# A change to a kernel

A Trainium2 kernel in raw Bass. Each change is traced through the code before it is run; then its result is given, and at the end why.

## The inputs

From the reference program:

~~~python
kernel_name = 'mk_gnn_resnorm_d4_gnn_r8_8b0f88'
~~~

The reference program's inputs, by name, type and shape:

~~~text
x: float32 [12500, 32]
src: int32 [212500]
dst: int32 [212500]
edge_attr_3: float32 [212500, 3]
L0_gnn_W1: float32 [32, 64]
L0_gnn_b1: float32 [64]
L0_gnn_W2: float32 [64, 64]
L0_gnn_b2: float32 [64]
L0_gnn_W3: float32 [64, 64]
L0_gnn_b3: float32 [64]
L0_gnn_W4: float32 [64, 32]
L0_gnn_b4: float32 [32]
L2_gnn_W1: float32 [64, 32, 32]
L2_gnn_R1: float32 [32, 32]
L2_gnn_b1: float32 [32]
L2_gnn_g1: float32 [32]
L2_gnn_be1: float32 [32]
L2_gnn_W2: float32 [64, 32, 32]
L2_gnn_R2: float32 [32, 32]
L2_gnn_b2: float32 [32]
L2_gnn_g2: float32 [32]
L2_gnn_be2: float32 [32]
L2_gnn_W3: float32 [64, 32, 32]
L2_gnn_R3: float32 [32, 32]
L2_gnn_b3: float32 [32]
L2_gnn_g3: float32 [32]
L2_gnn_be3: float32 [32]
L3_gnn_w: float32 [4, 32, 32]
L3_gnn_fc_w: float32 [1, 64]
L3_gnn_fc_b: float32 [1]
L3_gnn_bias: float32 [32]
~~~

## The kernel

This version passes the check below. Parts that the changes do not touch are left out, as marked.

~~~python
from contextlib import ExitStack
import concourse.bass as bass
from concourse import mybir
F32 = mybir.dt.float32
BF16 = mybir.dt.bfloat16
F16 = mybir.dt.float16
I32 = mybir.dt.int32
ALU = mybir.AluOpType
ACT = mybir.ActivationFunctionType
AX = mybir.AxisListType
P = 128
N = 12500
# ... lines 13 to 17 left out
E = 212500
G = 16
TW = 12
GW = 144
SUB = 4
SUBS = G // SUB
ET = 1664
RING = 4
TURNS = ET // (RING * G)
HALVES = RING * TURNS
WIN = P
# ... lines 29 to 34 left out
LINEAR = ["gin1", "gin2", "gcn1", "gcn2"]
LW = 12
DT = 832
DENSE = {"gin1": 416, "gin2": 640, "gcn1": DT, "gcn2": DT}
UNIT = {"gin1": 32, "gin2": 40, "gcn1": 32, "gcn2": 32}
NEAR_TURNS = {"gin1": 13, "gin2": 8, "gcn1": 13, "gcn2": 13}
# ... lines 41 to 46 stand in the diff
NCH = 9
CODES = NCH * HIS * LW
GROUP = NCH * HIS * LW * OCT
KS = 4
K12 = KS * KS
BASIS = KS + K12
STARTS = (0, 352, 704, 1056, 1408)
SIZES = (384, 384, 384, 384, 256)
MOST = max(SIZES)
SEAM = 8
HEADS = 4
SCAL = 2 * HEADS
# ... lines 59 to 61 left out
assert ET * P >= E and NT % BT == 0 and BLOCKS % 2 == 0 and ET % P == 0 and HALVES * G == ET
# ... lines 63 to 68 left out
class Signal:
    WAY = ["close"]
    def __init__(self, sem, plan, lead=0, wide=None):
        self.sem, self.lead = sem, lead
        self.plans = {"close": plan, "wide": plan if wide is None else wide}
        self.bases = {}
        for way, events in self.plans.items():
            n, self.bases[way] = 0, {}
            for phase in events:
# ... lines 78 to 82 left out
    def events(self, phase):
        return self.plan[phase]
    def done(self, phase, k):
        return k + (self.bases[self.WAY[0]][phase] + self.lead + 1)
def build(nc, x, src_tile, dst_tile, dst_base, half_base, src_row, dst_ext, attr_tile, gW1, gb1, gW2, gb2, gW3, gb3,
          gW4, gb4, sW, sR, sb_, sg, sbe, aw, fc_w, fc_b, abias, out):
    ctx = ExitStack()
    with ctx:
# ... lines 91 to 97 left out
        basis_d = nc.dram_tensor("basis_d", [P, ET * BASIS], F32).ap()
# ... lines 99 to 110 left out
        nodes = sb("nodes", [P, SCAL * ET])
# ... lines 112 to 114 left out
        tb_h = nodes[:, tb_at:tb_at + NT * HID].rearrange("p (t c) -> p t c", c=HID)
        tb = nodes[:, tb_at:tb_at + NT * C].rearrange("p (t c) -> p t c", c=C)
        tb_att = nodes[:, tb_at:tb_at + NT * L3ROW].rearrange("p (t c) -> p t c", c=L3ROW)
        tilech = nodes[:, :].rearrange("p (c t) -> p c t", c=SCAL)
# ... lines 119 to 129 left out
        staged_counts = nodes[:, 0:GROUP].bitcast(BF16).rearrange("p (s n) -> p s n", s=2)
        code_i = nodes[:, 0:CODES].bitcast(I32)
        src_hi = nodes[:, CODES:CODES + DT]
        x_left = nodes[:, 0:NT * C].rearrange("p (t c) -> p t c", c=C)
        code_at = GROUP
        code_oh = nodes[:, code_at:code_at + 2 * CODES].bitcast(BF16).rearrange("p (s n) -> p s n", s=4)
        code_at += 2 * CODES
        lo_oh = nodes[:, code_at:code_at + SUB * P].bitcast(BF16).rearrange("p (s t n) -> p s t n", s=2, n=P)
        code_at += SUB * P
        code_iota = nodes[:, code_at:code_at + CODES // 2].bitcast(F16)
        def piece(p, r):
            n = UNIT[p] // OCT * (GROUP // NCH)
            if p == "gin1":
                return pieces1[:, r * n // 2:(r + 1) * n // 2].bitcast(BF16).rearrange("p (g n) -> p g n", n=GROUP // NCH)
            return nodes[:, r * n // 2:(r + 1) * n // 2].bitcast(BF16).rearrange("p (g n) -> p g n", n=GROUP // NCH)
        tile_of = [nodes[:, b * SCAL * MOST:(b + 1) * SCAL * MOST].rearrange("p (c t) -> p c t", c=SCAL) for b in range(2)]
# ... lines 146 to 154 stand in the diff
        self_row, own_row, dst_f = (xc_flat[:, free_at + j * MOST:free_at + (j + 1) * MOST] for j in range(3))
        assert free_at + 3 * MOST <= NT * C
        work = sb("work", [P, 11144])
# ... lines 158 to 163 left out
        bs = carve(2 * G * BASIS).rearrange("p (h t k) -> p h t k", h=2, k=BASIS)
# ... lines 165 to 171 left out
        mom = carve(2 * K12 * (GW + TW)).rearrange("p (h k n) -> p h k n", h=2, k=K12)
        vb = carve(SUB * K12 * TW).rearrange("p (s k j) -> p s k j", s=SUB, k=K12)
        at[0] = fork
        oh_half = carve(2 * G * GW).rearrange("p (h t j) -> p h t j", h=2, j=GW)
# ... lines 176 to 178 left out
        near_half = carve(2 * G * GW).rearrange("p (h t j) -> p h t j", h=2, j=GW)
        weighed = carve(SUBS * SUB * P).rearrange("p (s t n) -> p s t n", s=SUBS, n=P)
        after_row = carve(MOST)
# ... lines 182 to 212 left out
        attr = sb("attr", [P, 2, G, 3])
        hat = sb("hat", [P, G, 3, KS])
        bas = sb("bas", [P, 2, G, BASIS])
# ... lines 216 to 219 left out
        iota_f = sb("iota_f", [P, GW])
# ... lines 221 to 255 left out
        penr = sb("penr", [SCAL, P])
        carry = sb("carry", [SCAL, P + 1])
        init = sb("init", [P, SCAL])
# ... lines 259 to 264 stand in the diff
        every = {p: subs for p in AGGREGATES}
        made_u = {p: subs for p in SPLINE + ["apply"]}
        chunked = sum(SIZES) // G
# ... lines 268 to 270 left out
        added = Signal(sem("added"), {p: SUB * near_subs[p] for p in LINEAR}, lead=2 * SUB,
# ... lines 272 to 290 left out
        piece_used = Signal(sem("piece_used"), {p: units[p] * NCH for p in UNIT}, lead=3, wide={})
# ... lines 292 to 303 left out
        tiles_turned_ps, tiles_turned = sem("tiles_turned_ps"), sem("tiles_turned")
# ... lines 305 to 311 left out
        attr_in = [sem("attr_in0"), sem("attr_in1")]
        bas_ready = Signal(sem("bas_ready"), {"gin1": halves}, lead=2)
        turn_chain = sem("turn_chain")
        bas_out = [sem("bas_out0"), sem("bas_out1")]
# ... lines 316 to 351 left out
        LEADS = {"pe": [sums_ready, ut_ps, z_ready, mom_ps, agg_ps, out_ps, turned_ps, proj_ps, cturn_ps],
                 "dve": [added, u_ready, y_ready, v_ready, mom_added, agg_added, bas_ready, out_done, proj_done,
# ... lines 354 to 378 left out
        def piece_uses(p, r):
            return sum(c % PIECES[p] == r for c in range(NCH)) * units[p] if p == "gin1" else (
                units[p] * NCH // PIECES[p] if r < PIECES[p] else 0)
        def pieces_before(p):
# ... lines 383 to 390 stand in the diff
            hpt = near_halves(p) // NEAR_TURNS[p]
            steps, left = [], [(j, s) for j in range(hpt) for s in range(SUBS)]
            for c in range(UPT * NCH):
                upto = (c + 1) * hpt * SUBS // (UPT * NCH)
                steps.append((divmod(c, NCH), [left.pop(0) for _ in range(upto - (hpt * SUBS - len(left)))]))
            return hpt, steps
        def hold(eng, name, s, value):
            eng.wait_ge(s, value)
            eng.sem_inc(held[name], 1)
# ... lines 400 to 406 left out
        def flat(bank, n, rows_=P):
            return ps[0:rows_, bank:bank + -(-n // 512), :].rearrange("p b n -> p (b n)")[:, 0:n]
        STORES = ["gin2", "gcn1", "gcn2", "sp1", "sp2", "sp3", "collect"]
        LOADS = [
            (w1[0:C, :], gW1), (w1[C + 1:2 * C + 1, :], gW1), (w1[2 * C + 1:SPLIT1, :], gW1), (w2[:, :], gW2), (w3[0:HID, :], gW3), (w3[HID:2 * HID, :], gW3), (w4[:, :], gW4),
            (b1c[:, :], gb1.unsqueeze(1)), (b2c[:, :], gb2.unsqueeze(1)), (b3c[:, :], gb3.unsqueeze(1)),
            (b4r[:, :], gb4.partition_broadcast(P)),
            (wh[:, :], aw.rearrange("h f o -> (h f) o")),
            (fcr[:, :, :].rearrange("p s o -> p (s o)"), fc_w.broadcast_to([P, 2 * C])),
            (fcb[:, :], fc_b.partition_broadcast(P)), (abr[:, :], abias.partition_broadcast(P)),
        ]
        for q, t in enumerate(STARTS[1:]):
            LOADS.append((seam_i[:, q:q + 1], dst_base[:, t + SEAM:t + SEAM + 1].broadcast_to([P, 1])))
# ... lines 420 to 430 left out
        def _(sp):
            sp.dma_start(xn[:, :, :], x.rearrange("(t p) c -> p t c", p=P)).then_inc(xload, 16)
            for dst, src in ((target.bitcast(I32), dst_tile), (first_target.bitcast(I32), dst_base.broadcast_to([P, ET])),
# ... lines 434 to 440 left out
            def index_loads(p, close=True):
                near, ring = close and p in UNIT, ring_of(p, close)
                turns, hpt = (NEAR_TURNS[p], near_halves(p) // NEAR_TURNS[p]) if near else (TURNS, RING)
                first = DENSE[p] if near else 0
                if near and p == "gin1":
                    def load_idx(i, j):
                        r, use = j % ring, (hpt // ring) * i + j // ring
                        if not (isinstance(use, int) and use == 0):
                            sp.wait_ge(gathered[p][r], use * (16 * G))
                        sp.dma_start(idx[:, r, :],
# ... lines 451 to 462 stand in the diff
                        turn_(i, hpt)
                    turn_(turns - 1, hpt - ring)
                    return
                with sp.Fori(0, turns) as i:
                    for j in range(hpt):
                        k, r, h = hpt * i + j, j % ring, j % 2
                        tile0 = k * G + first
                        use = (hpt // ring) * i + j // ring
# ... lines 471 to 473 left out
                        if p == "gin1":
                            sp.wait_ge(bas_ready.sem, bas_ready.done(p, k - 2))
                            sp.dma_start(attr[:, h, :, :].rearrange("p t d -> p (t d)"),
                                         attr_tile[:, bass.ds(tile0 * 3, G * 3)]).then_inc(attr_in[h], 16)
                        if p in SPLINE:
# ... lines 479 to 482 left out
                            sp.dma_start(bs[:, h, :, :].rearrange("p t k -> p (t k)"),
                                         basis_d[:, bass.ds(tile0 * BASIS, G * BASIS)]).then_inc(basis_in[h], 16)
# ... lines 485 to 497 left out
            def load_rows(q, j):
                first, n, before = chunk_halves(q)
# ... lines 500 to 504 left out
            def collect_in_chunks():
                sp.dma_start(xc_flat[:, 0:ET].bitcast(I32), dst_tile).then_inc(near_in, 16)
                sp.dma_start(xc_flat[:, ET:ET + HALVES].bitcast(I32),
                             half_base.broadcast_to([P, HALVES])).then_inc(near_in, 16)
                load_segments(0)
                for k in range(HALVES):
# ... lines 511 to 514 left out
                    for q in range(len(STARTS) - 1):
                        first, n, _ = chunk_halves(q)
# ... lines 517 to 523 left out
                for q_ in range(q):
                    first, n, _ = chunk_halves(q_)
# ... lines 526 to 532 left out
            def rest(close):
                index_loads("gin1", close)
                sp.wait_ge(counted, 1)
                sp.dma_start(cnt_d.unsqueeze(0), acc[C:C + 1, 0:NP]).then_inc(cnt_out, 16)
                sp.wait_ge(cnt_out, 16)
                sp.dma_start(cnt_rows[:, :], cnt_d.rearrange("(t p) -> t p", p=P)).then_inc(cnt_in, 16)
                for p in PASSES[1:-1]:
                    store_table(p)
                    if p == "sp1":
                        for h in range(2):
                            sp.wait_ge(bas_out[h], 16 * (HALVES // 2))
# ... lines 544 to 566 left out
        def _(pool):
# ... lines 568 to 571 left out
            pool.iota(iota_i[:, :], pattern=[[1, GW]], base=0, channel_multiplier=0).then_inc(consts, 1)
# ... lines 573 to 578 left out
            def gathers(p, close=True):
                near, ring = close and p in UNIT, ring_of(p, close)
                turns, hpt = (NEAR_TURNS[p], near_halves(p) // NEAR_TURNS[p]) if near else (TURNS, RING)
# ... lines 582 to 616 left out
        def _(pe):
# ... lines 618 to 623 left out
            def window_sums(p, k, h, s, rhs_row):
                g = SUBS * k + s
                pe.wait_ge(added.sem, added.done(p, SUB * (g - 2) + SUB - 1))
# ... lines 627 to 650 left out
            def edge_pass(p):
                with pe.Fori(0, TURNS) as i:
                    for r in range(RING):
# ... lines 654 to 666 left out
                        elif p == "apply":
# ... lines 668 to 670 left out
                        else:
                            hold(pe, "pe", gathered[p][r], (i + 1) * (16 * G))
                            for s in range(SUBS):
# ... lines 674 to 684 stand in the diff
                if b % SUB == 0:
                    hold(pe, "pe", lo_made.sem, lo_made.done("gin1", n // SUB))
                hold(pe, "pe", code_made.sem, code_made.done("gin1", n))
                pe.wait_ge(evicted.sem, evicted.done("gin1", n - 2))
# ... lines 689 to 693 left out
            def piece_product(p, c, r, landed, sides):
                groups = UNIT[p] // OCT
                hold(pe, "pe", piece_in[r], landed * 16)
                for hi in range(HIS):
# ... lines 698 to 700 left out
                    got = piece(p, r)[:, :, hi * OCT * LW:(hi + 1) * OCT * LW]
                    for part, m, bank, at_ in sides:
                        to = ps[0:m, bank, at_:at_ + UNIT[p] * LW].rearrange("p (g n) -> p g n", g=groups)
                        last = nc.tensor.matmul(to, part[:, t, 0:m], got, start=(t == 0), stop=(t == NT - 1))
                last.then_inc(piece_used.sem, 1)
            def near_gin1(p):
                hpt = near_halves(p) // NEAR_TURNS[p]
                def dense(unit, c):
                    if c == 0:
                        hold(pe, "pe", unit_added.sem, unit_added.done(p, adds[p] * unit - 1))
                    uses = (NCH + 1) // 2 if c % 2 == 0 else NCH // 2
                    piece_product(p, c, c % 2, unit * uses + (c // 2 + 1), [(parts1, SPLIT1, 7, 0)])
                def turn_(i, first=False):
                    for o in range(STEPS):
                        for x, (j, s) in enumerate(gin1_subs(o)):
                            k, h, r = hpt * i + j, j % 2, j % 3
                            if s == 0:
                                hold(pe, "pe", onehot_ready.sem, onehot_ready.done(p, k))
                                hold(pe, "pe", gathered[p][r], ((hpt // 3) * i + (j // 3 + 1)) * (16 * G))
# ... lines 720 to 735 stand in the diff
                pe.wait_ge(parts_ready, list(UNIT).index(p) + 1)
                with pe.Fori(0, NEAR_TURNS[p]) as i:
                    for c, ((u, ch), subs_) in enumerate(steps):
# ... lines 739 to 742 left out
                        piece_product(p, ch, r, (UPT * NCH // npr) * i + (c // npr + 1 + n_in[r]), sides)
                        for j, s in subs_:
                            k, h, rr = hpt * i + j, j % 2, j % RING
                            if s == 0:
                                hold(pe, "pe", onehot_ready.sem, onehot_ready.done(p, k))
                                hold(pe, "pe", gathered[p][rr], ((hpt // RING) * i + (j // RING + 1)) * (16 * G))
                            near_sums(p, k, h, s, lambda q: rows(p, rr)[:, s * SUB + q, 0:acc_rows(p)])
            def moments(p):
                l = SPLINE.index(p)
                def times_kernels(k, h, part):
# ... lines 753 to 756 left out
                    for kk in range(part * SUBS, (part + 1) * SUBS):
                        last = nc.tensor.matmul(ps[0:C, 4 + h, 0:GW], wk[:, l, kk, :], mom[:, 1 - h, kk, 0:GW],
# ... lines 759 to 761 left out
                with pe.Fori(0, HALVES // 2) as i:
# ... lines 763 to 777 left out
            def half_sums(p, q):
                first, n, before = chunk_halves(q)
                with pe.Fori(0, n // 2) as i:
                    for h in range(2):
# ... lines 782 to 784 left out
                        for t in range(G):
# ... lines 786 to 788 left out
                            last = nc.tensor.matmul(ps[:, 4 + h, 0:GW], weighed[:, s, t % SUB, :], near_half[:, h, t, :],
# ... lines 790 to 792 left out
            def turn_rows(q):
                first, halves_, _ = chunk_halves(q)
                n, b = SIZES[q], SIZES[q] // P
                hold(pe, "pe", scal_copied.sem, scal_copied.done("collect", first + halves_ - 1))
# ... lines 797 to 801 left out
                    for r in range(b):
                        last = nc.tensor.transpose(ps[:, c % 4, r * P:(r + 1) * P], by_block[:, r, :], ident[:, :])
                    last.then_inc(rows_turned_ps, 1)
# ... lines 805 to 812 stand in the diff
                for carry_in in (carry[:, 0:P], carry[:, 1:P + 1]) * 2:
                    answer(lambda: nc.tensor.transpose(ps[0:SCAL, 5, 0:P], car[:, :], ident[:, :]))
                    answer(lambda: nc.tensor.transpose(ps[0:SCAL, 5, P:2 * P], pen8[:, :], ident[:, :]))
                    answer(lambda: nc.tensor.transpose(ps[:, 6, 0:SCAL], carry_in, ident[0:SCAL, 0:SCAL]))
            def turn(name):
                proj = {"sp1": rw[:, 0, :], "sp2": rw[:, 1, :], "sp3": rw[:, 2, :], "collect": v8[:, :]}.get(name)
                with pe.Fori(0, BLOCKS // 2) as i:
# ... lines 820 to 842 left out
            def sums_complete(eng, name, p, close):
                if p in added.plan:
                    hold(eng, name, added.sem, added.done(p, added.events(p) - 1))
                if close and p in UNIT:
                    hold(eng, name, unit_added.sem, unit_added.done(p, unit_added.events(p) - 1))
                if p in agg_added.plan:
                    hold(eng, name, agg_added.sem, agg_added.done(p, agg_added.events(p) - 1))
            def node_phase(p, close):
# ... lines 851 to 853 left out
                def hidden_product(b):
                    hold(pe, "pe", hid_ready.sem, hid_ready.done(p, b - (1 if p == "gin1" else 2)))
                    weight, bank = (w1, 0) if p == "gin1" else (w3, 2 * (b % 2))
# ... lines 857 to 911 left out
                    pe.wait_ge(evicted.sem, evicted.done("gin1", DT - 1))
# ... lines 913 to 941 left out
        def _(act):
# ... lines 943 to 953 left out
            def turn(name):
                with act.Fori(0, BLOCKS // 2) as i:
                    for h in range(2):
# ... lines 957 to 963 left out
                        nc.scalar.activation(dst, src, ACT.Copy).then_inc(turned.sem, 1)
            def hidden(p):
                bias = {"gin1": b1c, "gin2": b3c}[p]
                def relu(b):
                    bank = 0 if p == "gin1" else 2 * (b % 2)
                    hold(act, "act", hid_ps.sem, hid_ps.done(p, b))
                    hold(act, "act", out_ps.sem, out_ps.done(p, b - 2))
                    nc.scalar.activation(hid[0:HID, b % 2, :], flat(bank, BN, HID), ACT.Relu,
# ... lines 972 to 982 left out
            def store_basis():
                with act.Fori(0, HALVES // 2) as i:
                    for h in range(2):
                        k = 2 * i + h
                        act.wait_ge(bas_ready.sem, bas_ready.done("gin1", k))
                        act.dma_start(basis_d[:, bass.ds(k * (G * BASIS), G * BASIS)],
                                      bas[:, h, :, :].rearrange("p t k -> p (t k)")).then_inc(bas_out[h], 16)
            def store_counts():
                def load_piece(unit, c):
                    before = NCH * unit + (c - (2 if c >= 2 else 2 * c + 1))
                    hold(act, "act", piece_used.sem, piece_used.done("gin1", before))
                    if c == 0:
                        for h in range(2):
# ... lines 996 to 1010 stand in the diff
                            out_ = staged_counts[:, h, :].rearrange("p (q m t w) -> p q m t w", q=3, t=OCT, w=LW)
# ... lines 1012 to 1026 stand in the diff
                    for c in range(UPT * NCH):
                        u, ch = divmod(c, NCH)
                        hold(act, "act", piece_used.sem, piece_used.done(p, UPT * NCH * i + (c - npr)))
# ... lines 1030 to 1032 left out
            def copy_turned_rows(p):
                with act.Fori(0, HALVES // 2) as i:
                    for h in range(2):
                        for s in range(SUBS):
# ... lines 1037 to 1039 left out
                            nc.scalar.activation(ut[:, s % 2, :, :].rearrange("p t n -> p (t n)"), ps[:, s % 2, :],
                                                 ACT.Copy).then_inc(ut_ready.sem, 1)
            def clear_moments(p):
                def clear(h):
                    return nc.scalar.activation(mom[:, h, :, :], zero[:, :].unsqueeze(2).broadcast_to([P, K12, GW + TW]), ACT.Copy)
                clear(1).then_inc(mom_zero.sem, 1)
                clear(0).then_inc(mom_zero.sem, 1)
                with act.Fori(0, HALVES // 2) as i:
# ... lines 1048 to 1051 left out
            def collect():
                with act.Fori(0, TURNS) as i:
                    for r in range(RING):
# ... lines 1055 to 1058 left out
                        nc.scalar.activation(tilech[:, :, bass.ds(k * G, G)],
                                             rows("collect", r)[:, :, C:L3ROW].rearrange("p t c -> p c t"),
                                             ACT.Copy).then_inc(scal_copied.sem, 1)
            def collect_in_chunks():
                def keep(k):
# ... lines 1064 to 1067 left out
                    for q in range(len(STARTS)):
                        first, n, _ = chunk_halves(q)
                        if first <= k < first + n:
                            to = tile_of[q % 2][:, :, (k - first) * G:(k - first + 1) * G]
                            last = nc.scalar.activation(to, rows("collect", r)[:, :, C:L3ROW].rearrange("p t c -> p c t"), ACT.Copy)
                    last.then_inc(scal_copied.sem, 1)
                def rows_out_of_ps(q):
                    n = SIZES[q]
                    for c in range(SCAL):
                        hold(act, "act", rows_turned_ps, SCAL * q + c + 1)
                        nc.scalar.activation(row_of[:, c * MOST:c * MOST + n], ps[:, c % 4, 0:n], ACT.Copy).then_inc(rows_turned, 1)
                def exponentials(q):
                    n = SIZES[q]
                    hold(act, "act", exp_asked, q + 1)
                    heads = row_of.rearrange("p (c e) -> p c e", e=MOST)[:, 0:HEADS, 0:n]
                    nc.scalar.activation(heads, heads, ACT.Exp).then_inc(exp_done, 1)
                def weights_out_of_ps(q):
                    n, b = SIZES[q], SIZES[q] // P
# ... lines 1086 to 1092 stand in the diff
                    for wait, job in ((0, rows_out_of_ps), (5, exponentials), (7, weights_out_of_ps)):
                        late.setdefault(min(done + wait, HALVES - 1), []).append((job, q))
                for k in range(HALVES):
# ... lines 1096 to 1098 left out
            def chunk_turns(name, n):
                with act.Fori(0, n // 2) as i:
                    for h in range(2):
# ... lines 1102 to 1106 left out
                        else:
                            src = src.rearrange("p (r q) -> p r q", r=RCH)
                            dst = nodes[:, bass.ds(c * ET, ET)].rearrange("p (q r) -> p r q", r=RCH)
                        nc.scalar.activation(dst, src, ACT.Copy).then_inc(cturned.sem, 1)
            act.wait_ge(ones_set, 1)
            nc.scalar.activation(warm[:, :], work[:, C:C + 1], ACT.Copy)
# ... lines 1113 to 1118 left out
            def rest(close):
# ... lines 1120 to 1125 left out
                if close:
                    for h in range(2):
                        act.wait_ge(counts_out[h], 16 * (1 + DT // OCT // 2))
# ... lines 1129 to 1155 left out
        def _(dve):
# ... lines 1157 to 1160 left out
            def link(ins):
                count[0] += 1
                ins.then_inc(chain, 1)
                dve.wait_ge(chain, count[0])
# ... lines 1165 to 1232 left out
            def node_phase(p, close):
                if p in added.plan:
                    dve.wait_ge(added.sem, added.done(p, added.events(p) - 1))
                if close and p in UNIT:
                    dve.wait_ge(unit_added.sem, unit_added.done(p, unit_added.events(p) - 1))
                if p in agg_added.plan:
                    dve.wait_ge(agg_added.sem, agg_added.done(p, agg_added.events(p) - 1))
# ... lines 1240 to 1268 left out
            def make_basis(tl, i, h):
# ... lines 1270 to 1281 left out
                v.tensor_tensor(bas[:, h, :, KS:].rearrange("p t (a b) -> p t a b", b=KS),
                                hat[:, :, 2, :].unsqueeze(3).broadcast_to([P, G, KS, KS]),
                                hat[:, :, 1, :].unsqueeze(2).broadcast_to([P, G, KS, KS]), ALU.mult).then_inc(bas_ready.sem, 1)
# ... lines 1285 to 1297 left out
            def add_windows(p, k, s, firsts):
                m, g = acc_rows(p), SUBS * k + s
                hold(dve, "dve", sums_ready.sem, sums_ready.done(p, g))
                for q in range(SUB):
                    window = acc[0:m, bass.ds(firsts[s * SUB + q], WIN)]
                    dve.wait_ge(added.sem, added.done(p, SUB * g + q - 1))
                    v.tensor_tensor(window, window, ps[0:m, 6 + s % 2, q * WIN:(q + 1) * WIN], ALU.add)\
                     .then_inc(added.sem, 1)
            def weight_rows(p, k, h, r, s, close=False):
# ... lines 1307 to 1316 left out
                v.tensor_tensor(u0[:, s % 2, :, :].rearrange("p t (a c) -> p t a c", c=C),
                                rows(p, r)[:, t0:t0 + SUB, 0:C].unsqueeze(2).broadcast_to([P, SUB, 4, C]),
                                wts.unsqueeze(3).broadcast_to([P, SUB, 4, C]), ALU.mult).then_inc(u_ready.sem, 1)
# ... lines 1320 to 1330 left out
            def edge_pass(p):
# ... lines 1332 to 1334 left out
                with dve.Fori(0, TURNS) as i:
                    tl = TurnLink(i, 4 * RING) if p == "gin1" else None
                    for r in range(RING):
# ... lines 1338 to 1354 left out
                        elif p == "apply":
# ... lines 1356 to 1371 left out
            def near_one_hots(p, k, h):
                hold(dve, "dve", sums_ready.sem, sums_ready.done(p, SUBS * (k - 2) + SUBS - 1))
                v.tensor_tensor(oh_near(p)[:, h, :, :], iota_f[:, 0:LW].unsqueeze(1).broadcast_to([P, G, LW]),
                                loc[:, bass.ds(k * G + DENSE[p], G)].unsqueeze(2).broadcast_to([P, G, LW]),
                                ALU.is_equal).then_inc(onehot_ready.sem, 1)
            def firsts_from(tile0, n):
                dve.load(regs[0:n], base[0:1, bass.ds(tile0, n)])
# ... lines 1379 to 1389 stand in the diff
                    hold(dve, "dve", built.sem, built.done("gin1", n - SUB - 1))
                    for q in range(SUB):
# ... lines 1392 to 1397 left out
            def near_gin1(p):
                hpt = near_halves(p) // NEAR_TURNS[p]
                tl_base = turn_base[0]
                def add_dense(unit, n_added):
                    dve.wait_ge(added.sem, added.done(p, n_added - 1))
                    add_unit(p, unit, [(SPLIT1, 7, 0)])
                    dve.wait_ge(unit_added.sem, unit_added.done(p, adds[p] * (unit + 1) - 1))
                def turn_(i, tl, first=False):
                    for o in range(STEPS):
                        n = OCT * (STEPS * i + o)
                        for b in range(4):
                            code_one_hots(n + b, b)
                        make_basis(tl, (STEPS // 2) * i + o // 2, o % 2)
                        for x, (j, s) in enumerate(gin1_subs(o)):
                            k = hpt * i + j
                            add_near(p, k, s, firsts_from(k * G + (s * SUB + DENSE[p]), SUB))
                            if s == 0:
                                near_one_hots(p, k + 1, (j + 1) % 2)
# ... lines 1416 to 1423 stand in the diff
                tl.close(1)
                with dve.Fori(1, NEAR_TURNS[p]) as i:
# ... lines 1426 to 1432 stand in the diff
                for t0 in (oct_ * OCT for oct_ in octs):
                    firsts = firsts_from(unit * UNIT[p] + t0, OCT)
                    for t in range(OCT):
                        for e, (m, bank, from_) in enumerate(sides):
                            n = adds[p] * unit + (t0 + t) * len(sides) + e
                            at_ = from_ + (t0 + t) * LW
                            window = acc[0:m, bass.ds(firsts[t], LW)]
                            dve.wait_ge(unit_added.sem, unit_added.done(p, n - 1))
                            v.tensor_tensor(window, window, ps[0:m, bank, at_:at_ + LW], ALU.add)\
                             .then_inc(unit_added.sem, 1)
            def near_pass(p):
                hpt, steps = near_plan(p)
                turns = NEAR_TURNS[p]
                def add_octs(unit, u, octs, n_added):
                    dve.wait_ge(added.sem, added.done(p, n_added - 1))
                    add_unit(p, unit, [(P, 2 * u, 0), (HID, 2 * u + 1, 0)] if p == "gin2" else [(3 * C, u, 0)], octs)
                    dve.wait_ge(unit_added.sem, unit_added.done(
                        p, adds[p] * unit + adds[p] // UNIT[p] * OCT * (octs[-1] + 1) - 1))
                def turn_(i, first=False):
                    n_added = 0
                    for (u, ch), subs_ in steps:
                        if 1 <= ch <= UNIT[p] // OCT and not (first and u == 0):
                            add_octs(UPT * i + (u - 1), (u - 1) % UPT, [ch - 1], SUB * (SUBS * hpt * i + n_added))
                        for j, s in subs_:
                            k = hpt * i + j
                            add_near(p, k, s, firsts_from(k * G + (s * SUB + DENSE[p]), SUB))
                            if s == 0:
                                near_one_hots(p, k + 1, (j + 1) % 2)
                            n_added += 1
# ... lines 1462 to 1483 left out
            def moments(p):
# ... lines 1485 to 1508 left out
                def add_aggregate(k, h):
                    first = dve.value_load(half_prev[0:1, bass.ds(k, 1)], min_val=0, max_val=N)
# ... lines 1511 to 1513 left out
                    v.tensor_tensor(to, to, ps[0:C, 4 + h, 0:GW], ALU.add).then_inc(agg_added.sem, 1)
                def turn_(i, last):
                    for r in range(RING):
                        k, h, after = RING * i + r, r % 2, (r + 1) % RING
                        more = not (last and r == RING - 1)
                        if more:
                            close_one_hots(k + 1, 1 - h)
                        dve.load(regs, offs[0:1, bass.ds(k * G, G)])
                        places = [dve.snap(r, min_val=0, max_val=GW - 1) for r in regs]
                        hold(dve, "dve", mom_zero.sem, mom_zero.done(p, k + 1))
                        for t in range(G):
                            add_moments(k, h, t, places[t])
                            pair = t + SUB - 1
                            if t % 2 == 1 and pair < G:
                                one_hot_basis(k, h, pair)
                            elif t % 2 == 1 and more:
                                one_hot_basis(k + 1, 1 - h, pair - G)
                            s = t // SUB
                            if t % SUB == SUB - 1 and s + 2 < SUBS:
                                weight_rows(p, k, h, r, s + 2, close=True)
                            elif t % SUB == SUB - 1 and more:
                                weight_rows(p, k + 1, 1 - h, after, s + 2 - SUBS, close=True)
                            if t == G - SUB - 2 and more:
                                rows_here(i + (r + 1) // RING, after)
                            if t == G - 2:
                                add_aggregate(k, h)
# ... lines 1540 to 1545 left out
                with dve.Fori(0, TURNS - 1) as i:
                    turn_(i, False)
                turn_(TURNS - 1, True)
                add_aggregate(HALVES, 0)
            def places_in_half():
                near = xc_flat[:, 0:ET].bitcast(I32)
                first_of = xc_flat[:, ET:ET + HALVES].bitcast(I32)
                by_half = (lambda a: a.rearrange("p (k t) -> p k t", t=G))
                dve.wait_ge(near_in, 32)
# ... lines 1555 to 1560 stand in the diff
                    m = j + before
                    hold(dve, "dve", sums_ready.sem, sums_ready.done(p, SUBS * m + SUBS - 1))
                    dve.wait_ge(agg_added.sem, agg_added.done(p, m - 1))
                    to = acc[:, bass.ds(to_node, GW)]
                    v.tensor_tensor(to, to, ps[:, 4 + h, 0:GW], ALU.add).then_inc(agg_added.sem, 1)
# ... lines 1566 to 1572 stand in the diff
                    for s in range(SUBS):
                        hold(dve, "dve", sums_ready.sem, sums_ready.done(p, SUBS * (m - 1) + s))
                        v.tensor_tensor(
                            weighed[:, s, :, :].rearrange("p t (a c) -> p t a c", c=C),
                            weigh_in[:, h, s * SUB:(s + 1) * SUB, 0:C].unsqueeze(2).broadcast_to([P, SUB, HEADS, C]),
                            weights[:, :, bass.ds(j * G + s * SUB, SUB)].rearrange("p h t -> p t h")
                            .unsqueeze(3).broadcast_to([P, SUB, HEADS, C]), ALU.mult).then_inc(u_ready.sem, 1)
                dve.wait_ge(tiles_turned, HEADS * (q + 1))
                weigh(0, 0, before // 2 + 1)
                with dve.Fori(0, n // 2 - 1) as i:
                    dve.load(regs[0:2], half_prev[0:1, bass.ds(2 * i + (first + 1), 2)])
# ... lines 1584 to 1587 left out
                dve.load(regs[0:2], half_prev[0:1, first + n - 1:first + n + 1])
# ... lines 1589 to 1592 left out
            def chunk_turns(name, n):
                with dve.Fori(0, n // 2) as i:
                    for h in range(2):
                        c = 2 * i + h
                        hold(dve, "dve", cturn_ps.sem, cturn_ps.done(name, c - 2))
                        if name == "rows":
                            src = nodes[:, bass.ds(c * ET, ET)].rearrange("p (q r) -> p r q", r=RCH)
# ... lines 1600 to 1709 left out
            first = by_half(first_target.bitcast(I32))[:, :, 0:1].broadcast_to([P, ET // G, G])
# ... lines 1711 to 1723 left out
            def rest(close):
# ... lines 1725 to 1730 left out
                if close:
# ... lines 1732 to 1740 left out
                    dve.wait_ge(unit_added.sem, unit_added.done("gin1", unit_added.events("gin1") - 1))
                    for h in range(2):
                        dve.wait_ge(counts_out[h], 16 * (1 + DT // OCT // 2))
                else:
                    edge_pass("gin1")
                dve.wait_ge(added.sem, added.done("gin1", added.events("gin1") - 1))
# ... lines 1747 to 1757 left out
                dve.wait_ge(fm_done.sem, fm_done.done("gin1", BLOCKS - 1))
# ... lines 1759 to 1822 left out
def kernel(x, src, dst, edge_attr_3, L0_gnn_W1, L0_gnn_b1, L0_gnn_W2, L0_gnn_b2, L0_gnn_W3, L0_gnn_b3, L0_gnn_W4,
# ... lines 1824 to 1826 left out
    import numpy as np
    import concourse.bacc as bacc
    from concourse.bass_utils import run_bass_kernel_spmd
    x, src, dst, attr = (np.asarray(a) for a in (x, src, dst, edge_attr_3))
# ... lines 1831 to 1837 stand in the diff
        "src_tile": src_pad.reshape(ET, P).T,
        "dst_tile": dst_pad.reshape(ET, P).T,
        "dst_base": dst_pad.reshape(ET, P)[:, 0].reshape(1, ET),
# ... lines 1841 to 1847 stand in the diff
        "sb1": L2_gnn_b1, "sb2": L2_gnn_b2, "sb3": L2_gnn_b3, "sg1": L2_gnn_g1, "sg2": L2_gnn_g2, "sg3": L2_gnn_g3,
        "sbe1": L2_gnn_be1, "sbe2": L2_gnn_be2, "sbe3": L2_gnn_be3,
        "aw": L3_gnn_w, "fc_w": L3_gnn_fc_w, "fc_b": L3_gnn_fc_b, "abias": L3_gnn_bias,
    }
    arrays = {f"in_{k}": np.ascontiguousarray(v) for k, v in arrays.items()}
    nc = bacc.Bacc("TRN2", target_bir_lowering=False, num_devices=1)
    ap = {k[3:]: nc.dram_tensor(k, a.shape, mybir.dt.from_np(a.dtype), kind="ExternalInput").ap() for k, a in arrays.items()}
# ... lines 1855 to 1861 left out
~~~

## The check

Each version is built for the chip and then run in the instruction-level simulator with its race detector on. The run must end, and the outputs must be finite and agree with the reference within bounds. A version can fail by a data race, a semaphore race, a deadlock, NaN or inf, wrong values, a read of memory that it has not written, or a refusal by the build. The simulator fills memory that was never written with NaN and refuses most reads of bytes that still belong to an earlier tile.

## Change 1, to the kernel above

~~~diff
--- before.py
+++ after.py
@@ -41,6 +41,7 @@
 UPT = 2
 PIECES = {"gin1": 2, "gin2": 2, "gcn1": 3, "gcn2": 3}
 STEPS = 8
+FIRST_DENSE = STEPS - 3
 SPLIT1 = 3 * C + 1
 OCT = 8
 HIS = 11
@@ -146,9 +147,7 @@
         seg_at = 2 * SCAL * MOST
         row_of = nodes[:, seg_at:seg_at + SCAL * MOST]
         seg_of = nodes[:, seg_at + SCAL * MOST:seg_at + (SCAL + HEADS) * MOST]
-        weights = nodes[:, seg_at + (SCAL + HEADS) * MOST:seg_at + (SCAL + 2 * HEADS) * MOST]\
-            .rearrange("p (c t) -> p c t", c=HEADS)
-        seg_at += (SCAL + 2 * HEADS) * MOST
+        seg_at += (SCAL + HEADS) * MOST
         dst_row, before_row = nodes[:, seg_at:seg_at + MOST], nodes[:, seg_at + MOST:seg_at + 2 * MOST]
         assert seg_at + 2 * MOST <= SCAL * ET
         free_at = ET + HALVES
@@ -259,6 +258,8 @@
         ps = ctx.enter_context(nc.psum_tensor("ps", [P, 8, 512], F32))
         oh_close = ps[:, 6, 0:2 * G * TW].rearrange("p (h t j) -> p h t j", h=2, j=TW)
         near_basis = ps[:, 7, 0:2 * G * KS].rearrange("p (h t k) -> p h t k", h=2, k=KS)
+        weights = ps[:, 1:4, :].rearrange("p b n -> p (b n)")[:, 0:HEADS * MOST].rearrange("p (c t) -> p c t", c=HEADS)
+        places = ps[:, 7, 0:GW]
         halves, subs = HALVES, HALVES * SUBS
         AGGREGATES = [p for p in PASSES if p != "collect"]
         near_subs = {p: near_halves(p) * SUBS for p in LINEAR}
@@ -383,8 +384,8 @@
             return [sum(piece_uses(q, r) for q in list(UNIT)[:list(UNIT).index(p)]) for r in range(3)]
         def gin1_subs(o):
             return [divmod(m, SUBS) for m in range(3 * o, 3 * o + 3)]
-        def sums_bank(p, s):
-            return 6 if p == "gin1" else 6 + s % 2
+        def sums_place(p, s):
+            return (6, 256 * (s % 2)) if p == "gin1" else (6 + s % 2, 0)
         def oh_near(p):
             return oh_near1 if p == "gin1" else oh_near2
         def near_plan(p):
@@ -451,12 +452,11 @@
                                      src_tile[:, bass.ds((hpt * i + j) * G + first, G)]).then_inc(idx_in[r], 16)
                     def turn_(i, ahead):
                         for o in range(STEPS):
-                            k, h = STEPS * i + o, o % 2
                             if o < ahead:
                                 load_idx(i, o + ring)
-                            sp.wait_ge(bas_ready.sem, bas_ready.done(p, k - 2))
-                            sp.dma_start(attr[:, h, :, :].rearrange("p t d -> p (t d)"),
-                                         attr_tile[:, bass.ds(k * (G * 3), G * 3)]).then_inc(attr_in[h], 16)
+                    for h in range(2):
+                        sp.dma_start(attr[:, h, :, :].rearrange("p t d -> p (t d)"),
+                                     attr_tile[:, h * G * 3:(h + 1) * G * 3]).then_inc(attr_in[h], 16)
                     for j in range(ring):
                         load_idx(0, j)
                     with sp.Fori(0, turns - 1) as i:
@@ -674,11 +674,11 @@
                                 window_sums(p, k, h, s, lambda q: rows(p, r)[:, s * SUB + q, 0:acc_rows(p)])
             def near_sums(p, k, h, s, row):
                 g = SUBS * k + s
-                bank = sums_bank(p, s)
-                pe.wait_ge(added.sem, added.done(p, SUB * (g - (1 if p == "gin1" else 2)) + SUB - 1))
+                bank, at_ = sums_place(p, s)
+                pe.wait_ge(added.sem, added.done(p, SUB * (g - 2) + SUB - 1))
                 for q in range(SUB):
                     m = acc_rows(p)
-                    last = nc.tensor.matmul(ps[0:m, bank, q * LW:(q + 1) * LW], row(q),
+                    last = nc.tensor.matmul(ps[0:m, bank, at_ + q * LW:at_ + (q + 1) * LW], row(q),
                                             oh_near(p)[:, h, s * SUB + q, :], start=True, stop=True)
                 last.then_inc(sums_ready.sem, 1)
             def build_counts(n, b):
@@ -720,16 +720,16 @@
                             near_sums(p, k, h, s, lambda q: rows(p, r)[:, s * SUB + q, 0:acc_rows(p)])
                             for b in range(3 * x, min(3 * x + 3, OCT)):
                                 build_counts(OCT * (STEPS * i + o) + b, b)
+                            if first and o >= FIRST_DENSE:
+                                dense(0, 3 * (o - FIRST_DENSE) + x)
                         if not first:
-                            dense(i - 1, o)
+                            dense(i, o)
                             if o == STEPS - 1:
-                                dense(i - 1, NCH - 1)
+                                dense(i, NCH - 1)
                 pe.wait_ge(parts_ready, 1)
                 turn_(0, first=True)
                 with pe.Fori(1, NEAR_TURNS[p]) as i:
                     turn_(i)
-                for c in range(NCH):
-                    dense(NEAR_TURNS[p] - 1, c)
             def near_pass(p):
                 hpt, steps = near_plan(p)
                 npr, n_in = PIECES[p], pieces_before(p)
@@ -805,8 +805,10 @@
             def turn_weights(q):
                 hold(pe, "pe", alpha_made, q + 1)
                 for c in range(HEADS):
+                    if c >= 2:
+                        hold(pe, "pe", tiles_turned, HEADS * q + c - 1)
                     for r in range(SIZES[q] // P):
-                        last = nc.tensor.transpose(ps[:, c, r * P:(r + 1) * P],
+                        last = nc.tensor.transpose(ps[:, 6 * (c % 2), r * P:(r + 1) * P],
                                                    row_of[:, c * MOST + r * P:c * MOST + (r + 1) * P], ident[:, :])
                     last.then_inc(tiles_turned_ps, 1)
             def carries():
@@ -996,15 +998,21 @@
                             act.wait_ge(counts_out[h], 32 * unit + 16 * 3)
                     act.dma_start(piece("gin1", c % 2),
                                   counts_d[bass.ds(unit * 4, 4), c, :, :].rearrange("g p n -> p g n")).then_inc(piece_in[c % 2], 16)
-                def turn_(i, first=False):
+                def turn_(i, first=False, last=False):
                     for o in range(STEPS):
                         k, h = STEPS * i + o, o % 2
                         if not first:
-                            load_piece(i - 1, o + 1)
-                        act.wait_ge(bas_ready.sem, bas_ready.done("gin1", k))
-                        act.dma_start(basis_d[:, bass.ds(k * (G * BASIS), G * BASIS)],
-                                      bas[:, h, :, :].rearrange("p t k -> p (t k)")).then_inc(bas_out[h], 16)
+                            load_piece(i, o + 1)
+                        elif o == FIRST_DENSE:
+                            load_piece(0, 0)
+                            load_piece(0, 1)
                         for b in range(OCT):
+                            if b == SUB + 1:
+                                act.wait_ge(bas_ready.sem, bas_ready.done("gin1", k))
+                                act.dma_start(basis_d[:, bass.ds(k * (G * BASIS), G * BASIS)],
+                                              bas[:, h, :, :].rearrange("p t k -> p (t k)")).then_inc(bas_out[h], 16)
+                                act.dma_start(attr[:, h, :, :].rearrange("p t d -> p (t d)"),
+                                              attr_tile[:, bass.ds((k + 2) * (G * 3), G * 3)]).then_inc(attr_in[h], 16)
                             hold(act, "act", built.sem, built.done("gin1", OCT * k + b))
                             if b == 0:
                                 hold(act, "act", counts_out[h], 16 * (STEPS // 2) * i + 16 * (o // 2 + 1))
@@ -1012,15 +1020,18 @@
                             nc.scalar.activation(out_[:, :, :, b, :],
                                                  ps[:, 3 * (b % 2):3 * (b % 2) + 3, 0:CODES // 3]
                                                  .rearrange("p q (m w) -> p q m w", w=LW), ACT.Copy).then_inc(evicted.sem, 1)
+                            c = 3 * (o - FIRST_DENSE) + (b // 3 if b < OCT - 1 else 2) + 2
+                            if first and o >= FIRST_DENSE and b in (2, 5, OCT - 1) and c < NCH:
+                                load_piece(0, c)
                         act.wait_ge(evicted.sem, evicted.done("gin1", OCT * k + OCT - 1))
                         act.dma_start(counts_d[bass.ds(k, 1), :, :, :].rearrange("g c p n -> p (g c) n"),
                                       staged_counts[:, h, :].rearrange("p (c n) -> p c n", c=NCH)).then_inc(counts_out[h], 16)
-                    load_piece(i, 0)
+                    if not last:
+                        load_piece(i + 1, 0)
                 turn_(0, first=True)
-                with act.Fori(1, NEAR_TURNS["gin1"]) as i:
+                with act.Fori(1, NEAR_TURNS["gin1"] - 1) as i:
                     turn_(i)
-                for c in range(1, NCH):
-                    load_piece(NEAR_TURNS["gin1"] - 1, c)
+                turn_(NEAR_TURNS["gin1"] - 1, last=True)
             def load_counts(p):
                 groups, npr = UNIT[p] // OCT, PIECES[p]
                 with act.Fori(0, NEAR_TURNS[p]) as i:
@@ -1086,7 +1097,8 @@
                     for c in range(HEADS):
                         hold(act, "act", tiles_turned_ps, HEADS * q + c + 1)
                         nc.scalar.activation(weights[:, c, 0:n].rearrange("p (q r) -> p r q", r=b),
-                                             ps[:, c, 0:n].rearrange("p (r q) -> p r q", r=b), ACT.Copy).then_inc(tiles_turned, 1)
+                                             ps[:, 6 * (c % 2), 0:n].rearrange("p (r q) -> p r q", r=b),
+                                             ACT.Copy).then_inc(tiles_turned, 1)
                 late = {}
                 for q in range(len(STARTS)):
                     done = sum(chunk_halves(q)[:2]) - 1
@@ -1379,11 +1391,12 @@
                 return [dve.snap(reg, min_val=0, max_val=N) for reg in regs[0:n]]
             def add_near(p, k, s, firsts):
                 m, g = acc_rows(p), SUBS * k + s
+                bank, at_ = sums_place(p, s)
                 hold(dve, "dve", sums_ready.sem, sums_ready.done(p, g))
                 for q in range(SUB):
                     window = acc[0:m, bass.ds(firsts[q], LW)]
                     dve.wait_ge(added.sem, added.done(p, SUB * g + q - 1))
-                    v.tensor_tensor(window, window, ps[0:m, sums_bank(p, s), q * LW:(q + 1) * LW], ALU.add)\
+                    v.tensor_tensor(window, window, ps[0:m, bank, at_ + q * LW:at_ + (q + 1) * LW], ALU.add)\
                      .then_inc(added.sem, 1)
             def code_one_hots(n, b):
                 if b % SUB == 0:
@@ -1416,8 +1429,7 @@
                             if x < 2:
                                 code_one_hots(n + 4 + 2 * x, 4 + 2 * x)
                                 code_one_hots(n + 5 + 2 * x, 5 + 2 * x)
-                    if not first:
-                        add_dense(i - 1, SUB * (SUBS * hpt * i + SUBS * hpt))
+                    add_dense(i, SUB * (SUBS * hpt * i + SUBS * hpt))
                 near_one_hots(p, 0, 0)
                 tl = TurnLink(0, 4 * STEPS)
                 turn_(0, tl, first=True)
@@ -1426,7 +1438,6 @@
                     tl = TurnLink(i - 1, 4 * STEPS)
                     turn_(i, tl)
                 tl.close(NEAR_TURNS[p] - 1)
-                add_dense(NEAR_TURNS[p] - 1, added.events(p))
             def add_unit(p, unit, sides, octs=None):
                 octs = range(UNIT[p] // OCT) if octs is None else octs
                 hold(dve, "dve", piece_used.sem, piece_used.done(p, NCH * unit + (NCH - 1)))
@@ -1555,6 +1566,7 @@
                 link(v.tensor_tensor(by_half(xc_flat[:, 0:ET]), by_half(near),
                                      first_of.unsqueeze(2).broadcast_to([P, HALVES, G]), ALU.subtract))
                 link(v.tensor_copy(seams[:, :], seam_i[:, :]))
+                link(v.tensor_copy(places, iota_f[:, :]))
             def half_sums(p, q):
                 first, n, before = chunk_halves(q)
                 def add_half(j, h, to_node):
@@ -1566,7 +1578,7 @@
                 def weigh(j, h, uses):
                     m = j + before
                     hold(dve, "dve", sums_ready.sem, sums_ready.done(p, SUBS * (m - 2) + SUBS - 1))
-                    v.tensor_tensor(near_half[:, h, :, :], iota_f[:, :].unsqueeze(1).broadcast_to([P, G, GW]),
+                    v.tensor_tensor(near_half[:, h, :, :], places.unsqueeze(1).broadcast_to([P, G, GW]),
                                     xc_flat[:, bass.ds((j + first) * G, G)].unsqueeze(2).broadcast_to([P, G, GW]),
                                     ALU.is_equal).then_inc(onehot_ready.sem, 1)
                     hold(dve, "dve", rows_in[h], uses * 16)
@@ -1831,7 +1843,7 @@
     x_pad = np.concatenate([x, np.zeros((NP - N, C), x.dtype)])
     pad = np.full(P * ET - E, N, src.dtype)
     src_pad, dst_pad = np.concatenate([src, pad]), np.concatenate([dst, pad])
-    attr_pad = np.concatenate([attr, np.zeros((P * ET - E, 3), attr.dtype)])
+    attr_pad = np.concatenate([attr, np.zeros((P * (ET + 2 * G) - E, 3), attr.dtype)])
     outside = np.full(1, -1, dst.dtype)
     arrays = {
         "x": x_pad,
@@ -1841,7 +1853,7 @@
         "half_base": dst_pad.reshape(ET // G, G * P)[:, 0].reshape(1, ET // G),
         "src_row": src_pad.reshape(P, ET),
         "dst_ext": np.concatenate([outside, dst_pad, outside]),
-        "attr_tile": attr_pad.reshape(ET, P, 3).transpose(1, 0, 2).reshape(P, ET * 3),
+        "attr_tile": attr_pad.reshape(ET + 2 * G, P, 3).transpose(1, 0, 2).reshape(P, (ET + 2 * G) * 3),
         "gW1": L0_gnn_W1, "gb1": L0_gnn_b1, "gW2": L0_gnn_W2, "gb2": L0_gnn_b2,
         "gW3": L0_gnn_W3, "gb3": L0_gnn_b3, "gW4": L0_gnn_W4, "gb4": L0_gnn_b4,
         "sW1": L2_gnn_W1, "sW2": L2_gnn_W2, "sW3": L2_gnn_W3, "sR1": L2_gnn_R1, "sR2": L2_gnn_R2, "sR3": L2_gnn_R3,
~~~

### Trace

1. Hunks in order.
   - `FIRST_DENSE = 5` is added.
   - `weights` leaves `nodes`; `seg_at` shrinks by HEADS*MOST.
   - `weights` becomes `ps` banks 1 to 3 (4*384 = 1536 columns), and `places` becomes `ps[:, 7, 0:144]`.
   - `sums_bank` becomes `sums_place`: for gin1, bank 6 at column 0 or 256.
   - SP loses the in-loop attr loads and gains two initial ones.
   - `near_sums` takes the offset and waits for g-2 in every pass.
   - PE runs `dense(i, o)` in turn i; unit 0 goes into steps 5 to 7 of turn 0, and the tail is removed.
   - `turn_weights` uses banks 0 and 6 with waits on `tiles_turned`.
   - ACT gains attr loads for k+2, new piece-load places and a last turn.
   - The ACT weight copy reads banks 0 and 6.
   - `add_near` takes the offset; `add_dense(i)` moves into its own turn.
   - `places` is copied and read in `weigh`.
   - The host pads attr by 2*G tiles.

2. Attr. SP fills `attr` h=0,1 with halves 0,1. ACT waits for `bas_ready.done("gin1", k)`, then loads k+2 into h=k%2. Basis k has consumed load k, so two loads never share `attr_in[h]` in flight. The last loads are k=103, so half 105: columns 105*48 to 106*48 = 5088 = (1664+32)*3, which the padded array holds. The two surplus loads land in `attr` after its last basis. Whether anything later waits on `attr_in` is in left-out lines. No bound is broken.

3. Can ACT's later basis wait lock up? At step k, ACT evicts b=0..4 and then waits for basis k. DVE makes codes 0..3, then basis k, then codes 4 and 5 after the first `add_near`. Basis k needs attr k, issued at ACT step k-2, b=5. That point needs counts and basis of step k-2, which DVE has already issued. The chain always goes back in time, so it ends.

4. Unit 0 in turn 0. ACT at o=5 has issued counts groups 0..4. `load_piece(0, 0)` waits for `counts_out[h]` at 48, which is the initial increment plus two groups per side: groups 0..3. Pieces 0 and 1 are loaded there. Then c = 3*(o-5)+{0,1,2}+2 after b=2, 5, 7 gives 2,3,4, then 5,6,7, then 8.
   Piece 2 waits for use of piece 0. PE runs dense 0 after builds 0..2, which ACT has passed at b=2. Piece 3 waits for dense 1, after build 5. Piece 4 waits for dense 2, after build 7. None waits on itself.

5. Turn i from 1 to 11, then 12. Unit i needs groups 4i to 4i+3; turns before i made 8i groups, and 4i+3 <= 8i-1 for i >= 1. `load_piece(1, 0)` at the end of turn 0 waits for 32+48 = 80, i.e. 1+4 increments per side: eight groups, all issued. Its piece wait is index 9-1 = 8, the last user of buffer 0.
   In a turn, piece o+1 waits for dense o-1, and dense o needs piece o loaded a step earlier. `dense(i, 0)` holds for `unit_added` of unit i-1, which DVE gives at the end of turn i-1. Turn 12 loads pieces 1..8 and skips the next unit. The counts agree, and the removed tails have their work elsewhere.

6. Gin1 sums. The old pair was one bank 6 and a wait for group g-1 to be added. Now the wait is `added.done(p, SUB * (g - 2) + SUB - 1)`, and the place is `(6, 256 * (s % 2))`. As SUBS = 4, s parity is g parity; each region is 48 columns, 0..47 or 256..303. The bytes are disjoint and region g was emptied at g-2. No accumulation is open, since each matmul has start and stop, so cleared written-bits hurt nothing.

7. Are both regions in one bank safe between engines? The PSUM page of the Trainium skill says TensorE writing and VectorE reading one bank and quadrant at once raises PSUM_COLLISION, disjoint columns included, and that guarding must be by bank. So PE writing group g and DVE reading group g-1 need an order. A search for another one, at octet step o with groups m0, m1, m2:
   PE order is near_sums(m0), builds 0,1,2, near_sums(m1), builds 3,4,5, near_sums(m2), builds 6,7.
   DVE order is codes 0..3, basis, add_near(m0), codes 4,5, add_near(m1), codes 6,7, add_near(m2).
   Builds 0,1,2 hold for codes made before add_near(m0), and their `evicted` waits come from ACT. ACT's basis wait at b=5 also names nothing after basis. Near_sums(m1) then needs only added(m1-2), i.e. the group before m0. The one-hot and gather holds occur only at s == 0.

8. Real numbers: take o=0 of turn 0, groups 0, 1, 2. Near_sums(1) waits for added.done(p, -1), which the lead satisfies. PE writes `ps[0:m, 6, 256:304]` as soon as builds 0..2 are issued. DVE after `sums_ready` 0 executes four `tensor_tensor` reads of `ps[0:m, 6, 0:48]`, starting on the same partition 0. Nothing waits from one to the other. The same holds for group 2 against group 1: builds 3..5 need codes 4 and 5, made after add 0 but before add 1. A middle turn has dense(i, o) only after the three groups, so it does not separate m0 from m1. The conflict recurs through all 13 turns. The other passes put s%2 in banks 6 and 7, which keeps the two engines apart.

9. Collect weights. The ACT writes are 4-byte and DVE has one PSUM input in each of the two `weigh` operations, so they are legal. Transposes c=2 and c=3 wait for `tiles_turned` 4q+1 and 4q+2, the copies out of banks 0 and 6. DVE waits for HEADS*(q+1). `turn_rows` writes `c % 4`, banks 0..3, over old weights; if PE issues it after `half_sums(q-1)`, the `u_ready` waits cover the reads, but the PE order is in left-out lines.

10. `places` is filled by `link(v.tensor_copy(places, iota_f[:, :]))` before any `weigh`; 144 columns match. `near_basis` shares these bytes, in `moments`. Printed collect code puts nothing else in bank 7. The shrunken `seg_at` moves rows down within the asserted bound.

11. Weighing: the semaphore counts and piece schedule close, and the collect moves show no printed fault. The gin1 sums lost the wait that kept PE out of bank 6 while DVE reads it, and disjoint columns do not replace it. That is met first, in the first octet step, as an unordered PSUM bank conflict. The remaining doubt is whether the detector reports it for disjoint columns.

Verdict before the run: it fails with a data race (chance of passing: 27 in 100).

### Result

The version failed with a data race.

~~~text
PsumBankConflict: PSUM bank conflict (core 0): PE WRITE(ps) and the earlier DVE READ(ps) both use PSUM bank 6, partitions 0-31, and nothing orders them: the earlier instruction is DVE instruction #76 and engine PE is only synchronized with DVE instructions through #65.
Prior Instruction I-22683 : DVE TensorTensor out=[dt.float32@big_set:R[DVE_tmp_22686][[13312, 33], [1, 12]]] in=[dt.float32@big_set:R[DVE_tmp_22686][[13312, 33], [1, 12]], dt.float32@ps_set+3108:[[4096, 33], [1, 12]]] op=AluOpType.add  update:S[added]++1
Current Instruction I-6385 :  PE Matmult wait:S[added]>=8 out=[dt.float32@ps_set+3328:[[4096, 33], [1, 12]]] in=[dt.float32@work_set+1776:[[11144, 128], [1, 12]], dt.float32@work_set+144:[[11144, 128], [1, 33]]] start_tensor_calc=True stop_tensor_calc=True tile_size=(128, 64) tile_position=(0, 0) 
~~~

## Trying a fix

Steps 7 and 8 found this: PE's Matmult at `ps_set+3328` is group 1 at bank 6, column 256, and `added>=8` is only the lead; DVE's add reads `ps_set+3108` in that bank. Gin1 must wait for group g-1, as builds and dense occupy the other banks.

~~~diff
--- before.py
+++ after.py
@@ -676,5 +676,5 @@
                 g = SUBS * k + s
                 bank, at_ = sums_place(p, s)
-                pe.wait_ge(added.sem, added.done(p, SUB * (g - 2) + SUB - 1))
+                pe.wait_ge(added.sem, added.done(p, SUB * (g - (1 if p == "gin1" else 2)) + SUB - 1))
                 for q in range(SUB):
                     m = acc_rows(p)
~~~

Group 1 now waits for `added>=12`, so all four adds of group 0 finish first. Within its step, the add of m0 needs codes 0 to 3, a basis whose attr was loaded earlier and PE's sums of m0, issued before the new wait, so the new dense and piece schedule likely does not lock. The main remaining doubt is the collect pass: `weights` in banks 1 to 3 and `places` in bank 7 depend on left-out PE order and could show a second conflict. Chance of passing: 77 in 100.

The patched version passed the check.

The run confirms that one wait orders PE's write with DVE's read in bank 6, and that no second fault shows in the simulator; the patched version was not run on a chip. The patch puts back gin1's wait as it was before the change, which is the order needed, and keeps the other parts of the change. It gives up the overlap of group g's matmuls with the adds of group g-1, so the second column place in `sums_place` no longer buys any. The collect moves passed only together with the rest.

## Why change 1 failed

The rule comes from the PSUM page of the Trainium skill: TensorE and VectorE accesses to one bank and quadrant need an order, disjoint columns included.

Before the change, gin1's `near_sums` waited for group g-1, so all four adds out of bank 6 had finished before the next matmul wrote there. The page measures such an overlap on trn2 as an error with wrong reads, so a chip is exposed to harm whenever the accesses overlap.

The trace in hindsight. The forecast was right that the version fails with a data race. Steps 7 and 8 decided it and hold: first the missing order within one bank, then groups 0 and 1 with the wait met by the lead.

The result settles step 11's doubt: the detector does report disjoint columns of one bank. The recurrence "through all 13 turns" was not run on its own, since the run stopped at the first conflict. Steps 2, 9 and 10 lean on left-out lines for later `attr_in` waits, PE's order in collect and the use of `near_basis`. The patched version keeps those moves and passes, which settles them for the simulator only.

To carry over. When a buffer is doubled inside one PSUM bank, on the same quadrants, and a TensorE wait is relaxed from the previous group to the one before it, check that something still orders the matmul with VectorE's read of the previous group. Disjoint columns do not replace that order.
